# A change to a kernel

A Trainium2 kernel in raw Bass. Each change is traced through the code before it is run; then its result is given, and at the end why.

## The inputs

From the reference program:

~~~python
kernel_name = 'mk_cond_resid_d2_seqx_r8_51c48e'
~~~

The reference program's inputs, by name, type and shape:

~~~text
x: float32 [128, 32, 512]
itok_B_78_3631: int32 [128]
itok_B_6_15: int32 [128]
L0_cond_log_dt: float32 [32]
L0_cond_C: float32 [32, 64, 2]
L0_cond_log_A_real: float32 [32, 64]
L0_cond_A_imag: float32 [32, 64]
L0_cond_D: float32 [32]
L1_cond_base_weight: float32 [512, 512]
L1_cond_base_bias: float32 [512]
L1_cond_lora_A_w: float32 [32, 16, 512]
L1_cond_lora_B_w: float32 [32, 512, 16]
~~~

## The kernel

This version passes the check below. Lines that stand in the diff are not repeated here, as marked.

~~~python
import math
from contextlib import ExitStack
import concourse.bass as bass
from concourse import mybir
F32 = mybir.dt.float32
F32R = mybir.dt.float32r
I32 = mybir.dt.int32
ALU = mybir.AluOpType
ACT = mybir.ActivationFunctionType
P = 128
NB, NH, L = 128, 32, 512
NS = 64
LC = L // P
AD, R = 32, 16
NA, NC = 16, 32
BT = P // NH
NT = NB // BT
BR = BT * R
PAD = P + L
# ... lines 20 to 32 stand in the diff
            return ctx.enter_context(nc.sbuf_tensor(name, shape, dt))
        def pb(name, shape):
            return ctx.enter_context(nc.psum_tensor(name, shape, F32))
        def sem(name):
# ... lines 37 to 70 stand in the diff
        eye = sb("eye", [P, P])
        a_raw = sb("a_raw", [P, AD, LC * R])
# ... lines 73 to 95 stand in the diff
        xt_landed = [sem(f"xt_landed{s}") for s in range(TS)]
# ... lines 97 to 137 stand in the diff
                    sp.dma_start(b_raw[R * q:R * (q + 1), s, :],
                                 b_rows[bass.ds(i * R, R), :]).then_inc(b_landed[s], 16)
            def load_x_tile(t, s):
                sp.dma_start(x_t[:, s, :], x_tile[t]).then_inc(xt_landed[s], 16)
            def store(t, s):
                sp.wait_ge(o_done, t + 1)
# ... lines 144 to 149 stand in the diff
                sp.wait_ge(xlo_done, t + (1 - TS))
                load_x_tile(t, t % TS)
            with sp.Fori(1, NT // BS) as lap:
                for s in range(BS):
                    t = lap * BS + s
                    sp.wait_ge(bhi_done, t + (1 - BS))
                    sp.wait_ge(blo_done, t + (1 - BS))
                    load_b(t, s)
                    sp.wait_ge(xlo_done, t + (1 - TS))
                    load_x_tile(t, s % TS)
                    store(t - BS, s)
            for s in range(OS):
                store(NT - OS + s, s)
            for s in range(OS):
                sp.wait_ge(stored[s], 16 * (NT // OS))
        @block.gpsimd
        def _(pool):
            steps = [0]
            def link(ins):
# ... lines 169 to 201 stand in the diff
            pool.wait_ge(w_hi_done, 1)
            pool.wait_ge(w_eye, LC)
# ... lines 204 to 217 stand in the diff
            with pool.Fori(1, NT // TS) as lap:
                for s in range(TS):
                    pool.wait_ge(h_done, lap * TS + (s + 1 - TS))
                    gather(lap * TS + s, s)
# ... lines 222 to 257 stand in the diff
                    act.wait_ge(base_done, t + (1 - TS))
                act.activation(x_hi[:, s % TS, :, :].rearrange("p c n -> p (c n)"), x_t[:, s % TS, :],
                               ACT.Copy).then_inc(xhi_done, 1)
            def tile_b(t, s, lap, first):
                act.wait_ge(b_landed[s % BS], 16 * BT * (lap + 1))
# ... lines 263 to 273 stand in the diff
                tile_in(t, t, t < TS)
                tile_h(t - 1, t - 1, t - 1 < TS)
                tile_b(t, t, 0, t < TS)
            with act.Fori(1, NT // BS) as lap:
                for s in range(BS):
                    t = lap * BS + s
                    tile_in(t, s, False)
                    tile_h(t - 1, s + BS - 1, False)
                    tile_b(t, s, lap, False)
            tile_h(NT - 1, BS - 1, False)
        @block.vector
        def _(dve):
            steps = [0]
            def link(ins):
                steps[0] += 1
# ... lines 289 to 387 stand in the diff
                V.tensor_tensor(xt, xt, z_all[:, :, bass.ds(t * BT, BT), :].rearrange("p c b h -> p c (b h)"),
                                ALU.add).then_inc(x1_done, 1)
            def tile_in(t, s, first):
                dve.wait_ge(xhi_done, t + 1)
                if not first:
                    dve.wait_ge(base_done, t + (1 - TS))
                V.tensor_tensor(x_lo[:, s % TS, :, :].rearrange("p c n -> p (c n)"), x_t[:, s % TS, :],
                                x_hi[:, s % TS, :, :].rearrange("p c n -> p (c n)").bitcast(F32),
                                ALU.subtract).then_inc(xlo_done, 1)
            def tile_b(t, s, first):
                dve.wait_ge(bhi_done, t + 1)
                if not first:
                    dve.wait_ge(y_done, t + (1 - TS))
                V.tensor_tensor(b_hl[BR:P, s % TS, :], b_raw[:, s % BS, :],
# ... lines 402 to 410 stand in the diff
                                h_hi[0:BR, s % TS, :].bitcast(F32), ALU.subtract).then_inc(hlo_done, 1)
            def tile_out(t, s, lap, first):
                dve.wait_ge(y_done, t + 1)
                if not first:
# ... lines 415 to 421 stand in the diff
                last = isinstance(t, int) and t >= NT
                if not isinstance(t, int) or t >= 2:
                    tile_out(t - 2, s - 2, lap if s >= 2 else lap - 1, out_free)
                if not last:
                    tile_x1(t, s, lap * (OS // TS) + s // TS)
                    tile_in(t, s, free)
                if not isinstance(t, int) or 1 <= t <= NT:
                    tile_h(t - 1, s - 1, isinstance(t, int) and t - 1 < TS)
                if not last:
                    tile_b(t, s, free)
            for s in range(OS):
                step(s, s, 0, s < TS, True)
            for s in range(2):
                step(OS + s, s, 1, False, True)
            for s in range(2, OS):
                step(OS + s, s, 1, False, False)
            with dve.Fori(2, NT // OS) as lap:
                for s in range(OS):
                    step(lap * OS + s, s, lap, False, False)
            for s in range(2):
# ... lines 442 to 476 stand in the diff
                    pe.wait_ge(o_done, t + (1 - TS))
                terms = [(c, x, w) for c in range(LC) for x, w in ((x_hi, w_hi), (x_hi, w_lo), (x_lo, w_hi))]
                for n, (c, x, w) in enumerate(terms):
                    last = nc.tensor.matmul(y_ps[:, s, :], x[:, s, c, :], w[:, c, :], start=(n == 0), stop=False)
# ... lines 481 to 491 stand in the diff
                tile(t, t, True)
            with pe.Fori(1, NT // TS) as lap:
                for s in range(TS):
                    tile(lap * TS + s, s, False)
def kernel(**inputs):
    import numpy as np
    import concourse.bacc as bacc
    from concourse.bass_utils import run_bass_kernel_spmd
    g = {k: np.asarray(v) for k, v in inputs.items()}
    def both(a):
        return np.concatenate([a.T, a.T], axis=0)
# ... lines 503 to 519 stand in the diff
        "bias": g["L1_cond_base_bias"].reshape(1, L),
        "a_t": g["L1_cond_lora_A_w"].reshape(AD, R, LC, P).transpose(3, 0, 2, 1).reshape(P, AD, LC * R),
        "b_rows": g["L1_cond_lora_B_w"].transpose(0, 2, 1).reshape(AD * R, L),
    }
    arrays = {k: np.ascontiguousarray(v) for k, v in arrays.items()}
    nc = bacc.Bacc("TRN2", target_bir_lowering=False, num_devices=1)
    args = [nc.dram_tensor(k, a.shape, mybir.dt.from_np(a.dtype), kind="ExternalInput").ap()
            for k, a in arrays.items()]
    args.append(nc.dram_tensor("out", (NB * NH, L), F32, kind="ExternalOutput").ap())
    build(nc, *args)
    r = run_bass_kernel_spmd(nc, [arrays], core_ids=[0])
    return r.results[0]["out"].reshape(NB, NH, L)
~~~

## The check

Each version is built for the chip and then run in the instruction-level simulator with its race detector on. The run must end, and the outputs must be finite and agree with the reference within bounds. A version can fail by a data race, a semaphore race, a deadlock, NaN or inf, wrong values, a read of memory that it has not written, or a refusal by the build. The simulator fills memory that was never written with NaN and refuses most reads of bytes that still belong to an earlier tile.

## Change 1, to the kernel above

~~~diff
--- before.py
+++ after.py
@@ -20,13 +20,23 @@
 assert NA * NC == L and 2 * NS == P
 TWO_PI_HI = 6.28125
 TWO_PI_LO = 2 * math.pi - TWO_PI_HI
+PI = 3.1415925
 ROUND = 1.5 * 2.0 ** 23
+G = 8
+NG = NH // G
+NF = 2 * NA + NC
+LOG2_E = 1 / math.log(2)
+LN2_HI = 0.693359375
+LN2_LO = math.log(2) - LN2_HI
 XS = 4
-ZS = 2
+CS = 2
+ZS = 4
+KS = 2
 TS = 2
-BS = 4
-OS = 4
-def build(nc, x_conv, x_tile, params, phases, d_row, length, ids_row, w_t, bias, a_t, b_rows, out):
+BS = XS
+OS = XS
+assert TS == CS
+def build(nc, x_conv, x_tile, params, table, d_row, length, ids_row, w_t, bias, a_t, b_rows, out):
     ctx = ExitStack()
     with ctx:
         def sb(name, shape, dt=F32):
@@ -37,34 +47,39 @@
             return ctx.enter_context(nc.semaphore(name))
         k_pad = nc.dram_tensor("k_pad", (NH, PAD), F32, kind="Internal").ap()
         par = sb("par", [P, 5, NH])
-        ph = sb("ph", [P, 3, 4])
+        tab = sb("tab", [P, 3, NF])
         dt = sb("dt", [P, NH])
         ea = sb("ea", [P, NH])
         zr = sb("zr", [P, NH])
         zi = sb("zi", [P, NH])
-        sm = sb("sm", [P, 16, NH])
-        li = sb("li", [P, NA + NC], I32)
-        lf = sb("lf", [P, NA + NC])
-        TA, TC = NH * NA, NH * NC
-        gg = sb("gg", [P, NH, NA])
-        g2 = sb("g2", [P, NH, NA])
-        ee = sb("ee", [P, NH, NC])
-        k_sb = sb("k_sb", [NA, NH, NC])
-        d_at = sb("d_at", [NA, NH])
+        ez = sb("ez", [P, NH])
+        ex = sb("ex", [P, 4, NH])
+        ex_i = sb("ex_i", [P, NH], I32)
+        an = sb("an", [P, 2, 2, NH])
+        cs = sb("cs", [P, 2, NH])
+        sm = sb("sm", [P, 10, NH])
+        mag = sb("mag", [P, NH, NA + NC])
+        ang = sb("ang", [P, G, NF])
+        trn = sb("trn", [P, G, NF])
+        red = sb("red", [P, G, NF])
+        sines = sb("sines", [P, G, NF])
+        gg = sb("gg", [P, KS, G, NA])
+        g2 = sb("g2", [P, G, NA])
+        ee = sb("ee", [P, KS, G, NC])
+        k_sb = sb("k_sb", [NA, KS, G * NC])
+        d_sb = sb("d_sb", [1, NH * NC])
+        row0 = sb("row0", [1, NA])
         zero = sb("zero", [NH, P])
         pos = sb("pos", [P, LC, NB], I32)
         len_sb = sb("len_sb", [P, NB], I32)
         mask = sb("mask", [P, LC, NB])
         x_in = sb("x_in", [P, XS, L])
         strip = sb("strip", [P, XS, L])
+        xc_hi = sb("xc_hi", [P, CS, L], F32R)
+        xc_lo = sb("xc_lo", [P, CS, L], F32R)
+        s_hi = sb("s_hi", [P, CS, L], F32R)
+        s_lo = sb("s_lo", [P, CS, L], F32R)
         z_all = sb("z_all", [P, LC, NB, NH])
-        scratch = z_all[:, :, :, :].rearrange("p c b h -> p (c b h)")
-        mag = scratch[:, 0:TA + TC].rearrange("p (h a) -> p h a", h=NH)
-        ang = scratch[:, TA + TC:2 * (TA + TC)]
-        o = 2 * (TA + TC)
-        red = scratch[:, o:o + 2 * TA + TC]
-        o += 2 * TA + TC
-        trn = scratch[:, o:o + 2 * TA + TC]
         w_sb = sb("w_sb", [P, LC, L])
         w_hi = sb("w_hi", [P, LC, L], F32R)
         w_lo = sb("w_lo", [P, LC, L], F32R)
@@ -73,23 +88,25 @@
         a_hl = sb("a_hl", [P, AD, 2, LC * R], F32R)
         ids = sb("ids", [1, NB], I32)
         id_f = sb("id_f", [1, 2, NB])
-        ag = sb("ag", [P, TS, 2, LC, 2, BT, R], F32R)
-        own = sb("own", [P, BT, NH])
+        ag = sb("ag", [P, TS, LC, 2, BT, R], F32R)
+        own = sb("own", [BR, BT, NH])
         bias_sb = sb("bias_sb", [P, L])
         x_t = sb("x_t", [P, TS, L])
-        x_hi = sb("x_hi", [P, TS, LC, P], F32R)
-        x_lo = sb("x_lo", [P, TS, LC, P], F32R)
-        b_raw = sb("b_raw", [BR, BS, L])
+        x_hi = xc_hi[:, :, :].rearrange("p s (c n) -> p s c n", c=LC)
+        x_lo = xc_lo[:, :, :].rearrange("p s (c n) -> p s c n", c=LC)
+        b_raw = x_in[0:BR, :, :]
+        o_sb = strip
         b_hl = sb("b_hl", [P, TS, L], F32R)
-        h_m = sb("h_m", [P, TS, P])
+        h_b = sb("h_b", [BR, TS, P])
+        h_s = sb("h_s", [BR, TS, P])
+        h_m = sb("h_m", [BR, TS, P])
         h_hi = sb("h_hi", [P, TS, P], F32R)
         h_lo = sb("h_lo", [BR, TS, P], F32R)
-        o_sb = sb("o_sb", [P, OS, L])
-        k_ps = pb("k_ps", [P, 2, L])
+        k_ps = pb("k_ps", [P, KS, L])
         z_ps = pb("z_ps", [P, ZS, L])
         y_ps = pb("y_ps", [P, TS, L])
-        h_ps = pb("h_ps", [P, TS, L])
-        par_in, phase_in, d_in, len_in, ids_in = (sem(n) for n in ("par_in", "phase_in", "d_in", "len_in", "ids_in"))
+        h_ps = z_ps
+        par_in, table_in, d_in, len_in, ids_in = (sem(n) for n in ("par_in", "table_in", "d_in", "len_in", "ids_in"))
         w_in, a_in, bias_in = sem("w_in"), sem("a_in"), sem("bias_in")
         x_landed = [sem(f"x_landed{s}") for s in range(XS)]
         strip_landed = [sem(f"strip_landed{s}") for s in range(XS)]
@@ -97,41 +114,58 @@
         b_landed = [sem(f"b_landed{s}") for s in range(BS)]
         stored = [sem(f"stored{s}") for s in range(OS)]
         k_stored, pad_stored = sem("k_stored"), sem("pad_stored")
-        pool_step, dve_step, act_step = sem("pool_step"), sem("dve_step"), sem("act_step")
-        counters, exps0, z_ready = sem("counters"), sem("exps0"), sem("z_ready")
-        mags, exps1, reduced, sines = sem("mags"), sem("exps1"), sem("reduced"), sem("sines")
-        turn_ready = sem("turn_ready")
-        factors, k_done, k_ready, zeroed = sem("factors"), sem("k_done"), sem("k_ready"), sem("zeroed")
-        mask_ready, conv_done, x1_done = sem("mask_ready"), sem("conv_done"), sem("x1_done")
-        z_masked = sem("z_masked")
+        pool_step, dve_step = sem("pool_step"), sem("dve_step")
+        pos_ready, zeroed, ea_ready, zr_ready, ez_ready = (
+            sem(n) for n in ("pos_ready", "zeroed", "ea_ready", "zr_ready", "ez_ready"))
+        den_ready, exponents, mags, angle_ready, cs_ready, ct_ready = (
+            sem(n) for n in ("den_ready", "exponents", "mags", "angle_ready", "cs_ready", "ct_ready"))
+        reduced, sines_ready, factors, k_done, k_copied = (
+            sem(n) for n in ("reduced", "sines_ready", "factors", "k_done", "k_copied"))
+        conv_done, z_masked = sem("conv_done"), sem("z_masked")
+        x1_done = sem("x1_done")
+        xc_hi_done, xc_lo_done, s_hi_done, s_lo_done = (
+            sem(n) for n in ("xc_hi_done", "xc_lo_done", "s_hi_done", "s_lo_done"))
         w_eye, w_hi_done, w_split = sem("w_eye"), sem("w_hi_done"), sem("w_split")
         a_hi_done, a_split, ids_ready, own_ready = sem("a_hi_done"), sem("a_split"), sem("ids_ready"), sem("own_ready")
         gathered = sem("gathered")
         xhi_done, xlo_done, bhi_done, blo_done = sem("xhi_done"), sem("xlo_done"), sem("bhi_done"), sem("blo_done")
-        h_done, hm_done, hhi_done, hlo_done = sem("h_done"), sem("hm_done"), sem("hhi_done"), sem("hlo_done")
+        h_done, hb_done, hs_done, hm_done, hhi_done, hlo_done = (
+            sem(n) for n in ("h_done", "hb_done", "hs_done", "hm_done", "hhi_done", "hlo_done"))
         base_done, y_done, o_done = sem("base_done"), sem("y_done"), sem("o_done")
         block = ctx.enter_context(nc.Block())
         @block.sync
         def _(sp):
             sp.dma_start(par[:, :, :], params).then_inc(par_in, 16)
-            sp.dma_start(ph[:, :, :], phases).then_inc(phase_in, 16)
+            sp.dma_start(tab[:, :, :], table).then_inc(table_in, 16)
+            sp.dma_start(d_sb[:, :], d_row).then_inc(d_in, 16)
             sp.dma_start(ids[:, :], ids_row).then_inc(ids_in, 16)
-            sp.wait_ge(zeroed, 2)
-            sp.dma_start(d_at[0:1, :], d_row).then_inc(d_in, 16)
+            sp.wait_ge(zeroed, 1)
             sp.dma_start(k_pad[:, 0:P], zero[:, :]).then_inc(pad_stored, 16)
             sp.dma_start(len_sb[:, :], length.to_broadcast((P, NB))).then_inc(len_in, 16)
             def load_x(h, s):
                 sp.dma_start(x_in[:, s, :], x_conv[h]).then_inc(x_landed[s], 16)
+            def load_strip(h, s):
+                row = k_pad[bass.ds(h, 1), 1:1 + L]
+                src = bass.AP(tensor=row.tensor, offset=row.offset, ap=[[1, P], [1, L]])
+                sp.dma_start(strip[:, s, :], src).then_inc(strip_landed[s], 16)
             for s in range(XS):
                 load_x(s, s)
+            sp.dma_start(a_raw[:, :, :], a_t).then_inc(a_in, 16)
             sp.dma_start(w_sb[:, :, :], w_t).then_inc(w_in, 16)
-            sp.dma_start(a_raw[:, :, :], a_t).then_inc(a_in, 16)
             sp.dma_start(bias_sb[:, :], bias.to_broadcast((P, L))).then_inc(bias_in, 16)
+            sp.wait_ge(pad_stored, 16)
+            sp.wait_ge(k_stored, 16)
+            for s in range(XS):
+                load_strip(s, s)
             with sp.Fori(1, NH // XS) as lap:
+                sp.wait_ge(k_stored, lap * 8 + 16)
                 for s in range(XS):
-                    sp.wait_ge(conv_done, lap * XS + (s + 1 - XS))
-                    load_x(lap * XS + s, s)
-            sp.wait_ge(ids_ready, 4)
+                    h = lap * XS + s
+                    sp.wait_ge(xc_lo_done, h + (1 - XS))
+                    load_x(h, s)
+                    sp.wait_ge(s_lo_done, h + (1 - XS))
+                    load_strip(h, s)
+            sp.wait_ge(ids_ready, 1)
             def load_b(t, s):
                 for q in range(BT):
                     i = sp.value_load(ids[0:1, bass.ds(t * BT + q, 1)], min_val=0, max_val=AD - 1)
@@ -144,6 +178,7 @@
                 sp.dma_start(out[bass.ds(t * P, P), :], o_sb[:, s, :]).then_inc(stored[s], 16)
             for t in range(TS):
                 load_x_tile(t, t)
+            sp.wait_ge(xc_lo_done, NH)
             for t in range(BS):
                 load_b(t, t)
             for t in range(TS, BS):
@@ -169,33 +204,63 @@
                 steps[0] += 1
                 ins.then_inc(pool_step, 1)
                 pool.wait_ge(pool_step, steps[0])
-            nc.gpsimd.iota(li[:, 0:NA], pattern=[[NC, NA]], base=0, channel_multiplier=0)
-            nc.gpsimd.iota(li[:, NA:NA + NC], pattern=[[1, NC]], base=0,
-                           channel_multiplier=0).then_inc(counters, 1)
-            nc.gpsimd.memset(d_at[:, :], 0.0).then_inc(zeroed, 1)
-            nc.gpsimd.memset(zero[:, :], 0.0).then_inc(zeroed, 1)
-            pool.wait_ge(turn_ready, 1)
-            pool.wait_ge(z_ready, 1)
-            nc.gpsimd.tensor_tensor(mag[:, :, :], zr[:, :].unsqueeze(2).to_broadcast((P, NH, NA + NC)),
-                                    lf[:, :].unsqueeze(1).to_broadcast((P, NH, NA + NC)),
-                                    ALU.mult).then_inc(mags, 1)
-            nc.gpsimd.iota(pos[:, :, :], pattern=[[P, LC], [0, NB]], base=0,
-                           channel_multiplier=1).then_inc(counters, 1)
-            link(nc.gpsimd.memset(eye[:, :], 0.0))
-            link(nc.gpsimd.affine_select(out=eye[:, :], in_=eye[:, :], compare_op=ALU.not_equal, fill=1.0,
-                                         base=0, pattern=[[-1, P]], channel_multiplier=1))
-            link(nc.gpsimd.memset(own[:, :, :], 1.0))
-            for o in (0, BR):
-                half = own[o:o + BR, :, :]
-                link(nc.gpsimd.affine_select(out=half, in_=half, compare_op=ALU.is_ge, fill=0.0, base=0,
-                                             pattern=[[-R, BT], [0, NH]], channel_multiplier=1))
-                nc.gpsimd.affine_select(out=half, in_=half, compare_op=ALU.is_ge, fill=0.0, base=R - 1,
-                                        pattern=[[R, BT], [0, NH]], channel_multiplier=-1).then_inc(own_ready, 1)
-                pool.wait_ge(own_ready, 1 + o // BR)
+            g = nc.gpsimd
+            link(g.memset(zero[:, :], 0.0))
+            g.memset(row0[:, :], 0.0).then_inc(zeroed, 1)
+            pool.wait_ge(zeroed, 1)
+            g.memset(row0[:, 0:1], 1.0).then_inc(zeroed, 1)
+            g.iota(pos[:, :, :], pattern=[[P, LC], [0, NB]], base=0, channel_multiplier=1).then_inc(pos_ready, 1)
+            link(g.memset(eye[:, :], 0.0))
+            link(g.affine_select(out=eye[:, :], in_=eye[:, :], compare_op=ALU.not_equal, fill=1.0,
+                                 base=0, pattern=[[-1, P]], channel_multiplier=1))
+            link(g.memset(own[:, :, :], 1.0))
+            link(g.affine_select(out=own[:, :, :], in_=own[:, :, :], compare_op=ALU.is_ge, fill=0.0, base=0,
+                                 pattern=[[-R, BT], [0, NH]], channel_multiplier=1))
+            g.affine_select(out=own[:, :, :], in_=own[:, :, :], compare_op=ALU.is_ge, fill=0.0, base=R - 1,
+                            pattern=[[R, BT], [0, NH]], channel_multiplier=-1).then_inc(own_ready, 1)
+            pool.wait_ge(own_ready, 1)
+            pool.wait_ge(table_in, 16)
+            pool.wait_ge(zr_ready, 1)
+            g.tensor_tensor(mag[:, :, :], zr[:, :].unsqueeze(2).to_broadcast((P, NH, NA + NC)),
+                            tab[:, 0, NA:NF].unsqueeze(1).to_broadcast((P, NH, NA + NC)),
+                            ALU.mult).then_inc(exponents, 1)
+            pool.wait_ge(exponents, 1)
+            nr, ni, t1, t2, qr, qi = (sm[:, k, :] for k in range(6))
+            den, cr, ci = sm[:, 6, :], sm[:, 7, :], sm[:, 8, :]
+            ai, c_re, c_im = par[:, 1, :], par[:, 2, :], par[:, 3, :]
+            pool.wait_ge(ez_ready, 1)
+            pool.wait_ge(cs_ready, 1)
+            pool.wait_ge(den_ready, 1)
+            link(g.tensor_tensor(nr, ez[:, :], cs[:, 0, :], ALU.mult))
+            link(g.tensor_scalar(nr, nr, -1.0, 2.0, ALU.add, ALU.mult))
+            link(g.tensor_tensor(ni, ez[:, :], cs[:, 1, :], ALU.mult))
+            link(g.tensor_scalar(ni, ni, 2.0, None, ALU.mult))
+            link(g.tensor_tensor(t1, nr, ea[:, :], ALU.mult))
+            link(g.tensor_tensor(t2, ni, ai, ALU.mult))
+            link(g.tensor_tensor(t2, t2, t1, ALU.subtract))
+            link(g.tensor_tensor(qr, t2, den, ALU.mult))
+            link(g.tensor_tensor(t1, ni, ea[:, :], ALU.mult))
+            link(g.tensor_tensor(t2, nr, ai, ALU.mult))
+            link(g.tensor_tensor(t2, t2, t1, ALU.add))
+            link(g.tensor_tensor(qi, t2, den, ALU.mult))
+            link(g.tensor_tensor(t1, c_re, qr, ALU.mult))
+            link(g.tensor_tensor(t2, c_im, qi, ALU.mult))
+            link(g.tensor_tensor(cr, t1, t2, ALU.add))
+            link(g.tensor_tensor(t1, c_re, qi, ALU.mult))
+            link(g.tensor_tensor(t2, c_im, qr, ALU.mult))
+            g.tensor_tensor(ci, t2, t1, ALU.subtract).then_inc(ct_ready, 1)
+            pool.wait_ge(ct_ready, 1)
+            pool.wait_ge(ids_in, 16)
+            link(g.tensor_scalar(id_f[:, 0, :], ids[:, :], 0.0, float(AD), ALU.is_lt, ALU.mult))
+            link(g.tensor_tensor(id_f[:, 1, :], ids[:, :], id_f[:, 0, :], ALU.add))
+            link(g.tensor_scalar(id_f[:, 0, :], id_f[:, 1, :], 0.0, float(AD - 1), ALU.max, ALU.min))
+            g.tensor_copy(ids[:, :], id_f[:, 0, :]).then_inc(ids_ready, 1)
+            pool.wait_ge(ids_ready, 1)
             pool.wait_ge(w_in, 16)
             for c in range(LC):
                 d = w_sb[:, c, c * P:(c + 1) * P]
-                nc.gpsimd.tensor_tensor(d, d, eye[:, :], ALU.add).then_inc(w_eye, 1)
+                g.tensor_tensor(d, d, eye[:, :], ALU.add).then_inc(w_eye, 1)
+            pool.wait_ge(w_eye, LC)
             pool.wait_ge(a_hi_done, 1)
             nc.gpsimd.tensor_tensor(a_hl[:, :, 1, :], a_raw[:, :, :], a_hl[:, :, 0, :].bitcast(F32),
                                     ALU.subtract).then_inc(a_split, 1)
@@ -204,14 +269,18 @@
             nc.gpsimd.tensor_tensor(w_lo[:, :, :], w_sb[:, :, :], w_hi[:, :, :].bitcast(F32),
                                     ALU.subtract).then_inc(w_split, 1)
             pool.wait_ge(a_split, 1)
-            pool.wait_ge(ids_ready, 4)
+            def split_x(h, s):
+                pool.wait_ge(xc_hi_done, h + 1)
+                g.tensor_tensor(xc_lo[:, s % CS, :], x_in[:, s, :], xc_hi[:, s % CS, :].bitcast(F32),
+                                ALU.subtract).then_inc(xc_lo_done, 1)
+            with pool.Fori(0, NH // XS) as lap:
+                for s in range(XS):
+                    split_x(lap * XS + s, s)
             def gather(t, s):
                 for q in range(BT):
                     i = pool.value_load(ids[0:1, bass.ds(t * BT + q, 1)], min_val=0, max_val=AD - 1)
-                    src = a_hl[:, bass.ds(i, 1), :, :].bitcast(F32).rearrange("p o e (c r) -> p (o e c) r", c=LC)
-                    for d in range(2):
-                        last = nc.gpsimd.tensor_copy(
-                            ag[:, s, :, :, d, q, :].rearrange("p e c r -> p (e c) r"), src)
+                    src = a_hl[:, bass.ds(i, 1), :, :].bitcast(F32).rearrange("p o e (c r) -> p (o e) c r", c=LC)
+                    last = g.tensor_copy(ag[:, s, :, :, q, :].rearrange("p c e r -> p e c r"), src)
                 last.then_inc(gathered, 1)
             for t in range(TS):
                 gather(t, t)
@@ -222,36 +291,50 @@
         @block.scalar
         def _(act):
             act.wait_ge(par_in, 16)
-            nc.scalar.activation(dt[:, :], par[:, 4, :], ACT.Exp).then_inc(exps0, 1)
-            nc.scalar.activation(ea[:, :], par[:, 0, :], ACT.Exp).then_inc(exps0, 1)
-            act.wait_ge(z_ready, 1)
-            nc.scalar.activation(sm[:, 0, :], zr[:, :], ACT.Exp).then_inc(exps1, 1)
-            act.wait_ge(mags, 1)
-            nc.scalar.activation(mag[:, :, :], mag[:, :, :], ACT.Exp).then_inc(exps1, 1)
-            act.wait_ge(phase_in, 16)
-            act.wait_ge(reduced, 1)
-            nc.scalar.activation(sm[:, 1:3, :], sm[:, 3:5, :], ACT.Sin).then_inc(sines, 1)
-            for n, (o, e) in enumerate(((0, TA), (TA, 2 * TA), (2 * TA, 2 * TA + TC))):
-                act.wait_ge(reduced, n + 2)
-                nc.scalar.activation(trn[:, o:e], red[:, o:e], ACT.Sin, bias=ph[:, n, 0:1]).then_inc(sines, 1)
-            def load_strip(h, s):
-                row = k_pad[bass.ds(h, 1), 1:1 + L]
-                src = bass.AP(tensor=row.tensor, offset=row.offset, ap=[[1, P], [1, L]])
-                act.dma_start(strip[:, s, :], src).then_inc(strip_landed[s], 16)
+            nc.scalar.activation(ea[:, :], par[:, 0, :], ACT.Exp).then_inc(ea_ready, 1)
+            act.wait_ge(exponents, 1)
+            nc.scalar.activation(mag[:, :, :], mag[:, :, :], ACT.Exp).then_inc(mags, 1)
+            act.wait_ge(angle_ready, 1)
+            nc.scalar.activation(cs[:, :, :], an[:, 0, :, :], ACT.Sin).then_inc(cs_ready, 1)
+            def group_sines(k):
+                act.wait_ge(reduced, k + 1)
+                nc.scalar.activation(sines[:, :, :], red[:, :, :], ACT.Sin).then_inc(sines_ready, 1)
+            def group_store(k):
+                s = k % KS
+                act.wait_ge(k_done, k + 1)
+                if k >= KS:
+                    act.wait_ge(k_stored, 16 * (k - 1))
+                nc.scalar.activation(k_sb[:, s, :], k_ps[0:NA, s, 0:G * NC], ACT.Copy).then_inc(k_copied, 1)
+                act.wait_ge(k_copied, k + 1)
+                if k >= 1:
+                    act.wait_ge(k_stored, 16 * k)
+                act.dma_start(k_pad[k * G:(k + 1) * G, P:PAD].rearrange("h (a c) -> a h c", a=NA),
+                              k_sb[:, s, :].rearrange("a (h c) -> a h c", c=NC)).then_inc(k_stored, 16)
+            def split(h, s, lap, first):
+                act.wait_ge(x_landed[s], 16 * (lap + 1))
+                if not first:
+                    act.wait_ge(conv_done, h + (1 - CS))
+                act.activation(xc_hi[:, s % CS, :], x_in[:, s, :], ACT.Copy).then_inc(xc_hi_done, 1)
+                act.wait_ge(strip_landed[s], 16 * (lap + 1))
+                act.activation(s_hi[:, s % CS, :], strip[:, s, :], ACT.Copy).then_inc(s_hi_done, 1)
+            group_sines(0)
             act.wait_ge(a_in, 16)
             nc.scalar.activation(a_hl[:, :, 0, :], a_raw[:, :, :], ACT.Copy).then_inc(a_hi_done, 1)
+            group_store(0)
+            group_sines(1)
             act.wait_ge(w_eye, LC)
             nc.scalar.activation(w_hi[:, :, :], w_sb[:, :, :], ACT.Copy).then_inc(w_hi_done, 1)
-            act.wait_ge(k_ready, 2)
-            act.dma_start(k_pad[:, P:PAD].rearrange("h (a c) -> a h c", a=NA), k_sb[:, :, :]).then_inc(k_stored, 16)
-            act.wait_ge(k_stored, 16)
-            act.wait_ge(pad_stored, 16)
-            for s in range(XS):
-                load_strip(s, s)
-            with act.Fori(1, NH // XS) as lap:
+            group_store(1)
+            for h in range(2 * G):
+                split(h, h % XS, h // XS, h < CS)
+                k, i = h // G + 2, h % G
+                if i == 4:
+                    group_sines(k)
+                if i == 7:
+                    group_store(k)
+            with act.Fori(2 * G // XS, NH // XS) as lap:
                 for s in range(XS):
-                    act.wait_ge(conv_done, lap * XS + (s + 1 - XS))
-                    load_strip(lap * XS + s, s)
+                    split(lap * XS + s, s, lap, False)
             def tile_in(t, s, first):
                 act.wait_ge(x1_done, t + 1)
                 if not first:
@@ -263,11 +346,16 @@
                 if not first:
                     act.wait_ge(y_done, t + (1 - TS))
                 act.activation(b_hl[0:BR, s % TS, :], b_raw[:, s % BS, :], ACT.Copy).then_inc(bhi_done, 1)
+            def tile_hb(t, s):
+                act.wait_ge(h_done, t + 1)
+                act.activation(h_b[:, s % TS, :], h_ps[BR:P, s % TS, 0:P], ACT.Copy).then_inc(hb_done, 1)
             def tile_h(t, s, first):
+                tile_hb(t, s)
                 act.wait_ge(hm_done, t + 1)
                 if not first:
                     act.wait_ge(y_done, t + (1 - TS))
-                act.activation(h_hi[:, s % TS, :], h_m[:, s % TS, :], ACT.Copy).then_inc(hhi_done, 1)
+                for o in (0, BR):
+                    act.activation(h_hi[o:o + BR, s % TS, :], h_m[:, s % TS, :], ACT.Copy).then_inc(hhi_done, 1)
             tile_in(0, 0, True)
             tile_b(0, 0, 0, True)
             for t in range(1, BS):
@@ -289,99 +377,109 @@
                 ins.then_inc(dve_step, 1)
                 dve.wait_ge(dve_step, steps[0])
             V = nc.vector
-            dve.wait_ge(counters, 1)
-            V.tensor_copy(lf[:, :], li[:, :]).then_inc(turn_ready, 1)
+            def exp(dst, x):
+                c, k, r, q = (ex[:, n, :] for n in range(4))
+                link(V.tensor_scalar(c, x, -87.3, 88.0, ALU.max, ALU.min))
+                link(V.tensor_scalar(k, c, LOG2_E, ROUND, ALU.mult, ALU.add))
+                link(V.tensor_scalar(k, k, -ROUND, None, ALU.add))
+                link(V.scalar_tensor_tensor(r, k, -LN2_HI, c, ALU.mult, ALU.add))
+                link(V.scalar_tensor_tensor(r, k, -LN2_LO, r, ALU.mult, ALU.add))
+                link(V.tensor_scalar(ex_i[:, :], k, 127.0, 2.0 ** 23, ALU.add, ALU.mult))
+                link(V.tensor_scalar(q, r, 1 / 5040, None, ALU.mult))
+                for n in range(6, 0, -1):
+                    link(V.scalar_tensor_tensor(q, q, 1 / math.factorial(n), r, ALU.add, ALU.mult))
+                return V.scalar_tensor_tensor(dst, q, 1.0, ex_i[:, :].bitcast(F32), ALU.add, ALU.mult)
             dve.wait_ge(par_in, 16)
-            dve.wait_ge(exps0, 2)
-            V.scalar_tensor_tensor(zr[:, :], ea[:, :], -1.0, dt[:, :], ALU.mult, ALU.mult).then_inc(z_ready, 1)
+            link(exp(dt[:, :], par[:, 4, :]))
+            dve.wait_ge(ea_ready, 1)
+            V.scalar_tensor_tensor(zr[:, :], ea[:, :], -1.0, dt[:, :], ALU.mult, ALU.mult).then_inc(zr_ready, 1)
             link(V.tensor_tensor(zi[:, :], par[:, 1, :], dt[:, :], ALU.mult))
-            dve.wait_ge(turn_ready, 1)
-            V.tensor_tensor(ang[:, 0:TA].rearrange("p (h a) -> p h a", a=NA),
-                            zi[:, :].unsqueeze(2).to_broadcast((P, NH, NA)),
-                            lf[:, 0:NA].unsqueeze(1).to_broadcast((P, NH, NA)), ALU.mult).then_inc(dve_step, 1)
-            link(V.tensor_tensor(ang[:, TA:TA + TC].rearrange("p (h a) -> p h a", a=NC),
-                                 zi[:, :].unsqueeze(2).to_broadcast((P, NH, NC)),
-                                 lf[:, NA:NA + NC].unsqueeze(1).to_broadcast((P, NH, NC)), ALU.mult))
-            steps[0] += 1
+            for n, turns in ((0, 0.25), (1, 0.0)):
+                V.tensor_scalar(an[:, 1, n, :], zi[:, :], 1 / (2 * math.pi), turns, ALU.mult,
+                                ALU.add).then_inc(dve_step, 1)
+            steps[0] += 2
             dve.wait_ge(dve_step, steps[0])
-            def reduce_angle(dst, tmp, src, phase, turns, lo, hi):
-                link(V.tensor_scalar(tmp, src, 1 / (2 * math.pi), turns, ALU.mult, ALU.add))
-                link(V.tensor_scalar(tmp, tmp, ROUND, -ROUND, ALU.add, ALU.add))
-                link(V.scalar_tensor_tensor(dst, tmp, -TWO_PI_HI, src, ALU.mult, ALU.add))
-                link(V.scalar_tensor_tensor(dst, tmp, -TWO_PI_LO, dst, ALU.mult, ALU.add))
-                return V.tensor_scalar(dst, dst, lo, hi, ALU.max, ALU.min)
-            PI = 3.1415925
-            link(reduce_angle(sm[:, 3, :], sm[:, 5, :], zi[:, :], 0.0, 0.0, -PI, PI))
-            link(reduce_angle(sm[:, 6, :], sm[:, 5, :], zi[:, :], 0.0, 0.25, -PI - math.pi / 2, PI - math.pi / 2))
-            link(V.tensor_scalar(sm[:, 4, :], sm[:, 6, :], math.pi / 2, PI, ALU.add, ALU.min))
-            V.tensor_scalar(sm[:, 4, :], sm[:, 4, :], -PI, None, ALU.max).then_inc(reduced, 1)
-            dve.wait_ge(phase_in, 16)
-            for n, (src, o) in enumerate(((ang[:, 0:TA], 0), (ang[:, 0:TA], TA), (ang[:, TA:TA + TC], 2 * TA))):
-                w = src.shape[1]
-                reduce_angle(red[:, o:o + w], trn[:, o:o + w], src, None, ph[:, n, 1:2],
-                             ph[:, n, 2:3], ph[:, n, 3:4]).then_inc(reduced, 1)
-            nr, ni, den, t1, t2, qr, qi = (sm[:, k, :] for k in (7, 8, 9, 10, 11, 12, 13))
-            cr, ci = sm[:, 14, :], sm[:, 15, :]
-            ai = par[:, 1, :]
-            dve.wait_ge(exps1, 1)
-            dve.wait_ge(sines, 1)
-            link(V.tensor_tensor(nr, sm[:, 0, :], sm[:, 2, :], ALU.mult))
-            link(V.tensor_scalar(nr, nr, -1.0, None, ALU.add))
-            link(V.tensor_tensor(ni, sm[:, 0, :], sm[:, 1, :], ALU.mult))
-            link(V.tensor_tensor(t1, ea[:, :], ea[:, :], ALU.mult))
-            link(V.tensor_tensor(t2, ai, ai, ALU.mult))
-            link(V.tensor_tensor(t1, t1, t2, ALU.add))
-            link(V.reciprocal(den, t1))
-            link(V.tensor_tensor(t1, nr, ea[:, :], ALU.mult))
-            link(V.tensor_tensor(t2, ni, ai, ALU.mult))
-            link(V.tensor_tensor(t2, t2, t1, ALU.subtract))
-            link(V.scalar_tensor_tensor(qr, t2, 2.0, den, ALU.mult, ALU.mult))
-            link(V.tensor_tensor(t1, ni, ea[:, :], ALU.mult))
-            link(V.tensor_tensor(t2, nr, ai, ALU.mult))
-            link(V.tensor_tensor(t2, t2, t1, ALU.add))
-            link(V.scalar_tensor_tensor(qi, t2, -2.0, den, ALU.mult, ALU.mult))
-            link(V.tensor_tensor(t1, par[:, 2, :], qr, ALU.mult))
-            link(V.tensor_tensor(t2, par[:, 3, :], qi, ALU.mult))
-            link(V.tensor_tensor(cr, t1, t2, ALU.subtract))
-            link(V.tensor_tensor(t1, par[:, 2, :], qi, ALU.mult))
-            link(V.tensor_tensor(t2, par[:, 3, :], qr, ALU.mult))
-            link(V.tensor_tensor(ci, t1, t2, ALU.add))
-            f1 = trn[:, 0:TA].rearrange("p (h a) -> p h a", a=NA)
-            f2 = trn[:, TA:2 * TA].rearrange("p (h a) -> p h a", a=NA)
-            fe = trn[:, 2 * TA:2 * TA + TC].rearrange("p (h a) -> p h a", a=NC)
-            dve.wait_ge(exps1, 2)
-            dve.wait_ge(sines, 3)
-            link(V.tensor_tensor(gg[:, :, :], f1, cr.unsqueeze(2).to_broadcast((P, NH, NA)), ALU.mult))
-            link(V.tensor_tensor(g2[:, :, :], f2, ci.unsqueeze(2).to_broadcast((P, NH, NA)), ALU.mult))
-            link(V.tensor_tensor(gg[:, :, :], gg[:, :, :], g2[:, :, :], ALU.add))
-            V.tensor_tensor(gg[:, :, :], gg[:, :, :], mag[:, :, 0:NA], ALU.mult).then_inc(factors, 1)
-            dve.wait_ge(sines, 4)
-            V.tensor_tensor(ee[:, :, :], fe, mag[:, :, NA:NA + NC], ALU.mult).then_inc(factors, 1)
-            dve.wait_ge(k_done, 1)
-            link(V.tensor_copy(k_sb[:, :, :], k_ps[0:NA, :, :].rearrange("p u (h c) -> p (u h) c", c=NC)))
-            k_0 = k_sb[:, :, 0]
-            dve.wait_ge(d_in, 16)
-            V.tensor_tensor(k_0, k_0, d_at[:, :], ALU.add).then_inc(k_ready, 2)
-            dve.wait_ge(ids_in, 16)
-            V.tensor_scalar(id_f[:, 0, :], ids[:, :], 0.0, float(AD), ALU.is_lt, ALU.mult).then_inc(ids_ready, 1)
-            dve.wait_ge(ids_ready, 1)
-            V.tensor_tensor(id_f[:, 1, :], ids[:, :], id_f[:, 0, :], ALU.add).then_inc(ids_ready, 1)
-            dve.wait_ge(ids_ready, 2)
-            V.tensor_scalar(id_f[:, 0, :], id_f[:, 1, :], 0.0, float(AD - 1), ALU.max, ALU.min).then_inc(ids_ready, 1)
-            dve.wait_ge(ids_ready, 3)
-            V.tensor_copy(ids[:, :], id_f[:, 0, :]).then_inc(ids_ready, 1)
-            dve.wait_ge(counters, 2)
-            dve.wait_ge(len_in, 16)
-            link(V.tensor_tensor(mask[:, :, :], pos[:, :, :],
-                                 len_sb[:, :].unsqueeze(1).to_broadcast((P, LC, NB)), ALU.is_lt))
+            turns, angle = an[:, 1, :, :], an[:, 0, :, :]
+            link(V.tensor_scalar(turns, turns, ROUND, -ROUND, ALU.add, ALU.add))
+            link(V.scalar_tensor_tensor(angle, turns, -TWO_PI_HI, zi[:, :].unsqueeze(1).to_broadcast((P, 2, NH)),
+                                        ALU.mult, ALU.add))
+            link(V.scalar_tensor_tensor(angle, turns, -TWO_PI_LO, angle, ALU.mult, ALU.add))
+            link(V.tensor_scalar(an[:, 0, 0, :], an[:, 0, 0, :], math.pi / 2, None, ALU.add))
+            V.tensor_scalar(angle, angle, -PI, PI, ALU.max, ALU.min).then_inc(angle_ready, 1)
+            dve.wait_ge(zr_ready, 1)
+            exp(ez[:, :], zr[:, :]).then_inc(ez_ready, 1)
+            ai, den = par[:, 1, :], sm[:, 6, :]
+            link(V.tensor_tensor(sm[:, 9, :], ea[:, :], ea[:, :], ALU.mult))
+            link(V.tensor_tensor(den, ai, ai, ALU.mult))
+            link(V.tensor_tensor(den, den, sm[:, 9, :], ALU.add))
+            V.reciprocal(den, den).then_inc(den_ready, 1)
+            cr, ci = sm[:, 7, :], sm[:, 8, :]
+            l_col = tab[:, 0, :].unsqueeze(1).to_broadcast((P, G, NF))
+            turn_col = tab[:, 1, :].unsqueeze(1).to_broadcast((P, G, NF))
+            phase_col = tab[:, 2, :].unsqueeze(1).to_broadcast((P, G, NF))
+            def group(k):
+                hs, s = slice(k * G, (k + 1) * G), k % KS
+                wide = lambda a, n: a[:, hs].unsqueeze(2).to_broadcast((P, G, n))
+                def angles():
+                    link(V.tensor_tensor(ang[:, :, :], wide(zi, NF), l_col, ALU.mult))
+                def whole_turns():
+                    link(V.scalar_tensor_tensor(trn[:, :, :], ang[:, :, :], 1 / (2 * math.pi), turn_col,
+                                                ALU.mult, ALU.add))
+                    link(V.tensor_scalar(trn[:, :, :], trn[:, :, :], ROUND, -ROUND, ALU.add, ALU.add))
+                def reduce_hi():
+                    if k:
+                        dve.wait_ge(sines_ready, k)
+                    link(V.scalar_tensor_tensor(red[:, :, :], trn[:, :, :], -TWO_PI_HI, ang[:, :, :],
+                                                ALU.mult, ALU.add))
+                def reduce_lo():
+                    link(V.scalar_tensor_tensor(red[:, :, :], trn[:, :, :], -TWO_PI_LO, red[:, :, :],
+                                                ALU.mult, ALU.add))
+                def bound():
+                    link(V.tensor_tensor(red[:, :, :], red[:, :, :], phase_col, ALU.add))
+                    V.tensor_scalar(red[:, :, :], red[:, :, :], -PI, PI, ALU.max, ALU.min).then_inc(reduced, 1)
+                def multiply():
+                    dve.wait_ge(ct_ready, 1)
+                    dve.wait_ge(sines_ready, k + 1)
+                    if k >= KS:
+                        dve.wait_ge(k_done, k + 1 - KS)
+                    link(V.tensor_tensor(gg[:, s, :, :], sines[:, :, 0:NA], wide(cr, NA), ALU.mult))
+                    link(V.tensor_tensor(g2[:, :, :], sines[:, :, NA:2 * NA], wide(ci, NA), ALU.mult))
+                    link(V.tensor_tensor(gg[:, s, :, :], gg[:, s, :, :], g2[:, :, :], ALU.add))
+                def scale():
+                    dve.wait_ge(mags, 1)
+                    V.tensor_tensor(gg[:, s, :, :], gg[:, s, :, :], mag[:, hs, 0:NA], ALU.mult).then_inc(factors, 1)
+                    V.tensor_tensor(ee[:, s, :, :], sines[:, :, 2 * NA:NF], mag[:, hs, NA:NA + NC],
+                                    ALU.mult).then_inc(factors, 1)
+                return [angles, whole_turns, reduce_hi, reduce_lo, bound, multiply, scale]
+            dve.wait_ge(table_in, 16)
+            for k in range(2):
+                for do in group(k):
+                    do()
+                if k == 0:
+                    dve.wait_ge(pos_ready, 1)
+                    dve.wait_ge(len_in, 16)
+                    link(V.tensor_tensor(mask[:, :, :], pos[:, :, :],
+                                         len_sb[:, :].unsqueeze(1).to_broadcast((P, LC, NB)), ALU.is_lt))
             m2 = mask[:, :, :].rearrange("p c b -> p (c b)")
+            def split(h, s):
+                dve.wait_ge(s_hi_done, h + 1)
+                V.tensor_tensor(s_lo[:, s % CS, :], strip[:, s, :], s_hi[:, s % CS, :].bitcast(F32),
+                                ALU.subtract).then_inc(s_lo_done, 1)
             def head(h, s):
                 dve.wait_ge(conv_done, h + 1)
                 V.tensor_tensor(z_all[:, :, :, bass.ds(h, 1)].rearrange("p c b o -> p (c b o)"),
                                 z_ps[:, s % ZS, :], m2, ALU.mult).then_inc(z_masked, 1)
-            with dve.Fori(0, NH // ZS) as lap:
-                for s in range(ZS):
-                    head(lap * ZS + s, s)
+            for h in range(2 * G):
+                split(h, h % XS)
+                if h:
+                    head(h - 1, h - 1)
+                if h % G < 7:
+                    group(h // G + 2)[h % G]()
+            with dve.Fori(2 * G // XS, NH // XS) as lap:
+                for s in range(XS):
+                    split(lap * XS + s, s)
+                    head(lap * XS + s - 1, s - 1)
+            head(NH - 1, NH - 1)
             def tile_x1(t, s, lap):
                 dve.wait_ge(xt_landed[s % TS], 16 * (lap + 1))
                 xt = x_t[:, s % TS, :].rearrange("p (c n) -> p c n", c=LC)
@@ -402,9 +500,13 @@
                                 b_hl[0:BR, s % TS, :].bitcast(F32), ALU.subtract).then_inc(blo_done, 1)
             def tile_h(t, s, first):
                 dve.wait_ge(h_done, t + 1)
-                V.tensor_tensor(h_m[:, s % TS, :], h_ps[:, s % TS, 0:P],
+                dve.wait_ge(hb_done, t + 1)
+                V.tensor_tensor(h_s[:, s % TS, :], h_ps[0:BR, s % TS, 0:P], h_b[:, s % TS, :],
+                                ALU.add).then_inc(hs_done, 1)
+                dve.wait_ge(hs_done, t + 1)
+                V.tensor_tensor(h_m[:, s % TS, :], h_s[:, s % TS, :],
                                 own[:, :, :].rearrange("p b h -> p (b h)"), ALU.mult).then_inc(hm_done, 1)
-                dve.wait_ge(hhi_done, t + 1)
+                dve.wait_ge(hhi_done, 2 * t + 2)
                 if not first:
                     dve.wait_ge(y_done, t + (1 - TS))
                 V.tensor_tensor(h_lo[:, s % TS, :], h_m[0:BR, s % TS, :],
@@ -415,7 +517,7 @@
                     dve.wait_ge(stored[s % OS], 16 * lap)
                 V.tensor_tensor(o_sb[:, s % OS, :], y_ps[:, s % TS, :], bias_sb[:, :],
                                 ALU.add).then_inc(o_done, 1)
-            dve.wait_ge(own_ready, 2)
+            dve.wait_ge(own_ready, 1)
             dve.wait_ge(bias_in, 16)
             dve.wait_ge(z_masked, NH)
             def step(t, s, lap, free, out_free):
@@ -442,35 +544,48 @@
                 step(NT + s, s, NT // OS, False, False)
         @block.tensor
         def _(pe):
-            pe.wait_ge(factors, 2)
-            for h in range(NH):
-                u, o = divmod(h * NC, L)
-                last = nc.tensor.matmul(k_ps[0:NA, u, o:o + NC], gg[:, h, :], ee[:, h, :], start=True, stop=True)
-            last.then_inc(k_done, 1)
-            def head(s, lap, evacuated):
-                pe.wait_ge(x_landed[s], 16 * (lap + 1))
-                pe.wait_ge(strip_landed[s], 16 * (lap + 1))
-                if evacuated is not None:
-                    pe.wait_ge(z_masked, evacuated)
-                for m in range(LC):
-                    last = nc.tensor.matmul(z_ps[:, s % ZS, m * P:L], strip[:, s, m * P:(m + 1) * P], x_in[:, s, 0:L - m * P],
-                                            start=(m == 0), stop=(m == LC - 1))
+            pe.wait_ge(d_in, 16)
+            pe.wait_ge(zeroed, 2)
+            def group(k):
+                s = k % KS
+                pe.wait_ge(factors, 2 * (k + 1))
+                if k >= KS:
+                    pe.wait_ge(k_copied, k + 1 - KS)
+                nc.tensor.matmul(k_ps[0:NA, s, 0:G * NC], row0[:, :], d_sb[:, k * G * NC:(k + 1) * G * NC],
+                                 start=True, stop=False)
+                for i in range(G):
+                    last = nc.tensor.matmul(k_ps[0:NA, s, i * NC:(i + 1) * NC], gg[:, s, i, :], ee[:, s, i, :],
+                                            start=False, stop=(i == G - 1))
+                last.then_inc(k_done, 1)
+            def head(h, s, first):
+                pe.wait_ge(xc_lo_done, h + 1)
+                pe.wait_ge(s_lo_done, h + 1)
+                if not first:
+                    pe.wait_ge(z_masked, h + (1 - ZS))
+                terms = [(m, t, x) for m in range(LC) for t, x in ((s_hi, xc_hi), (s_hi, xc_lo), (s_lo, xc_hi))]
+                for n, (m, t, x) in enumerate(terms):
+                    last = nc.tensor.matmul(z_ps[:, s % ZS, m * P:L], t[:, s % CS, m * P:(m + 1) * P],
+                                            x[:, s % CS, 0:L - m * P], start=(n == 0), stop=(n == len(terms) - 1))
                 last.then_inc(conv_done, 1)
-            for s in range(XS):
-                head(s, 0, s + 1 - ZS if s >= ZS else None)
-            with pe.Fori(1, NH // XS) as lap:
+            group(0)
+            group(1)
+            for h in range(2 * G):
+                head(h, h % XS, h < ZS)
+                if h % G == 6:
+                    group(h // G + 2)
+            with pe.Fori(2 * G // XS, NH // XS) as lap:
                 for s in range(XS):
-                    head(s, lap, lap * XS + (s + 1 - ZS))
+                    head(lap * XS + s, s, False)
             def tile(t, s, first):
                 s %= TS
                 pe.wait_ge(gathered, t + 1)
                 pe.wait_ge(xhi_done, t + 1)
                 pe.wait_ge(xlo_done, t + 1)
                 if not first:
-                    pe.wait_ge(hm_done, t + (1 - TS))
-                terms = [(c, a, x) for c in range(LC) for a, x in ((0, x_hi), (0, x_lo), (1, x_hi))]
-                for n, (c, a, x) in enumerate(terms):
-                    last = nc.tensor.matmul(h_ps[:, s, 0:P], ag[:, s, a, c, :, :, :].rearrange("p d b r -> p (d b r)"),
+                    pe.wait_ge(hs_done, t + (1 - TS))
+                terms = [(c, x) for c in range(LC) for x in (x_hi, x_lo)]
+                for n, (c, x) in enumerate(terms):
+                    last = nc.tensor.matmul(h_ps[:, s, 0:P], ag[:, s, c, :, :, :].rearrange("p e b r -> p (e b r)"),
                                             x[:, s, c, :], start=(n == 0), stop=(n == len(terms) - 1))
                 last.then_inc(h_done, 1)
                 if not first:
@@ -481,11 +596,12 @@
                 last.then_inc(base_done, 1)
                 pe.wait_ge(bhi_done, t + 1)
                 pe.wait_ge(blo_done, t + 1)
-                pe.wait_ge(hhi_done, t + 1)
+                pe.wait_ge(hhi_done, 2 * t + 2)
                 pe.wait_ge(hlo_done, t + 1)
                 nc.tensor.matmul(y_ps[:, s, :], h_hi[:, s, :], b_hl[:, s, :], start=False, stop=False)
                 nc.tensor.matmul(y_ps[:, s, :], h_lo[:, s, :], b_hl[0:BR, s, :],
                                  start=False, stop=True).then_inc(y_done, 1)
+            pe.wait_ge(z_masked, NH)
             pe.wait_ge(w_hi_done, 1)
             pe.wait_ge(w_split, 1)
             for t in range(TS):
@@ -503,17 +619,20 @@
     c = g["L0_cond_C"]
     params = np.stack([both(g["L0_cond_log_A_real"]), both(g["L0_cond_A_imag"]), both(c[..., 0]), both(c[..., 1]),
                        np.broadcast_to(g["L0_cond_log_dt"][None, :], (P, NH))], axis=1)
-    pi, top = math.pi, 3.1415925
-    phases = np.zeros((P, 3, 4), np.float32)
-    for half, angles in enumerate(((pi / 2, pi, pi / 2), (0.0, pi / 2, pi))):
-        for n, a in enumerate(angles):
-            phases[half * NS:(half + 1) * NS, n] = (a, a / (2 * pi), -top - a, top - a)
+    table = np.zeros((P, 3, NF), np.float32)
+    table[:, 0] = np.concatenate([NC * np.arange(NA), NC * np.arange(NA), np.arange(NC)])
+    for half, phases in enumerate(((0.25, 0.5, 0.25), (0.0, 0.25, 0.5))):
+        turns = np.repeat(phases, (NA, NA, NC))
+        table[half * NS:(half + 1) * NS, 1] = turns
+        table[half * NS:(half + 1) * NS, 2] = 2 * math.pi * turns
+    d_row = np.zeros((NH, NC), g["L0_cond_D"].dtype)
+    d_row[:, 0] = g["L0_cond_D"]
     arrays = {
         "x_conv": g["x"].transpose(1, 2, 0).reshape(NH, LC, P, NB).transpose(0, 2, 1, 3)[:, ::-1].reshape(NH, P, L),
         "x_tile": g["x"].reshape(NT, P, LC, P).transpose(0, 3, 2, 1).reshape(NT, P, L),
         "params": params,
-        "phases": phases,
-        "d_row": g["L0_cond_D"].reshape(1, NH),
+        "table": table,
+        "d_row": d_row.reshape(1, NH * NC),
         "length": g["itok_B_78_3631"].reshape(1, NB),
         "ids_row": g["itok_B_6_15"].reshape(1, NB),
         "w_t": g["L1_cond_base_weight"].T.reshape(LC, P, L).transpose(1, 0, 2),
~~~

### Trace

**1. Hunks.**
- Constants: G=8, NG=4, NF=64; XS=4, CS=2, ZS=4, KS=2, TS=2; BS=OS=4.
- Buffers: scratch views of `z_all` go; `tab`, `ex`, `an`, `cs`, `sines`, `d_sb`, `row0`, `xc_*`, `s_*`, `h_b`, `h_s` come. `x_hi`/`x_lo` alias `xc_hi`/`xc_lo`, `b_raw` aliases `x_in`, `o_sb` aliases `strip`, `h_ps` aliases `z_ps`.
- Semaphores: `k_stored` now counts group stores, and split and stage counters are new.
- Sync queue: strips are loaded here, behind `k_stored`; `load_b` waits for `xc_lo_done`.
- GpSimd: constants, coefficients, ids, weight split, `split_x`, one-copy gather.
- ScalarE: sines and `group_store` per group, `split`, `tile_hb`, two `h_hi` copies.
- VectorE: polynomial `exp`, angle reduction per group, `split`/`head`, `h_s`.
- TensorE: a D-row matmul plus eight per group, three-term convolution, new h terms.
- Host: `table`, padded `d_row`.

**2. Space.** PSUM: `k_ps` 2 + `z_ps` 4 + `y_ps` 2 = 8 banks, all that exist. SBUF per partition: small setup tiles 4736 B, `mag` 6144, four angle tiles 8192, `gg`/`g2`/`ee`/`k_sb` 5632, `d_sb`/`row0`/`zero` 4672, `pos`/`len_sb`/`mask` 4608, `x_in`+`strip` 16384, `xc_*`+`s_*` 16384, `z_all` 65536, the w tiles 24576, `eye`+a tiles 25088, ids 1536, `ag`+`own` 4608, `bias_sb`+`x_t`+`b_hl` 10240, h tiles 5120. Total 203456 B against about 212992 usable. It fits with over 9 KB spare.

**3. Startup order.** The DVE `exp(dt)` is linked, then `ea_ready` is waited for, then `zr` is written with `zr_ready`. GpSimd waits for `table_in` and `zr_ready` before `mag`, and ScalarE waits for `exponents`. The coefficient block waits for `ez_ready`, `cs_ready` and `den_ready`. It writes `sm` rows 0-5, 7 and 8 only, while DVE writes 6 and 9. `row0` gets 0, then `pool.wait_ge(zeroed, 1)`, then 1.0; PE waits for `zeroed` 2 and `d_in` 16. No unwritten read is found here.

**4. Group pipeline.** Can sines of group k+1 overwrite `sines` while DVE still reads them? For group k+1 ScalarE waits for `reduced` k+2, which is raised after many linked DVE steps following `scale` of group k. DVE is strict FIFO, and a later step's completion has been waited for, so the reads are over. `red` is guarded by `dve.wait_ge(sines_ready, k)`. `gg`/`ee` slots wait for `k_done` k-1, and PE waits for `k_copied` k-1. In the k bank the D-row matmul with `start=True` covers all 256 columns, and the eight following ones add to disjoint 32-column pieces with `start=False`. That yields K plus D at column 0 of each head.

**5. Stores of k.** `group_store` is called with 0 and 1 up front, then inside `for h in range(2 * G)` at i=7: h=7 gives k=2, h=15 gives k=3. Each issues one DMA with `.then_inc(k_stored, 16)` and first waits for `k_stored` 16k, so the increments are serialised: 16, 32, 48, 64. No other printed increment of `k_stored` exists. Its final value is 64.

**6. Strip loads on the sync queue.** The prologue waits for 16 and loads heads 0-3, which belong to group 0. Partition p reads row offsets 1+p up to 1+127+511=639, inside PAD=640. The loop is `with sp.Fori(1, NH // XS) as lap:` with 32/4=8, so laps 1 to 7. The end is exclusive: passing loops such as `Fori(1, NT // BS)` with `t = lap * BS + s` depend on that, and an inclusive end would only raise the count further.

The wait is `sp.wait_ge(k_stored, lap * 8 + 16)`:
- lap 1 (heads 4-7): 24, met by store 1; group 0 has landed.
- lap 2 (heads 8-11): 32, groups 0-1 landed.
- lap 3: 40, met by store 2.
- lap 4 (heads 16-19): 48, group 2 landed.
- lap 5: 56, met by store 3.
- lap 6 (heads 24-27): 64, group 3 landed.
- lap 7 (heads 28-31): 72.

Is 24 a hazard, being a partial DMA count? The Trainium skill's DMA page says only the full count proves landing. At 24 the first DMA's 16 are all in, because store 1 was issued after `k_stored` reached 16, and lap 1 reads only group 0 bytes. The bytes that lap 1 reads have landed by then; whether the partial count 24 is a hazard of its own stays open here.

**7. The value 72.** Four stores give 64, and 72 would need a fifth. The sync queue stops at lap 7 before `load_x(28, 0)`. ScalarE in its own lap 7 waits for `x_landed[0]` at 128, which has only 112. Without `xc_hi_done` 29, GpSimd stops in `split_x`; DVE stops at `s_hi_done` 29; PE stops at `xc_lo_done` 29. Nothing can release any of them.

**8. Are laps 1 to 6 reachable?** Store 1 needs `group_sines(1)` and `w_eye`, whose w load is issued before the strip waits. Store 2 sits after `split(7)`, whose strip is loaded in lap 1; PE issues group 2 after head 6, and DVE scales it at h=6 after `split(6)`. Store 3 sits after `split(15)`, loaded in lap 3, which needs 48, given at h=7. There is no earlier cycle.

**9. Races before the stop.** `x_in` is refilled after `xc_lo_done` h-3; GpSimd's split follows ScalarE's copy through `xc_hi_done`, and PE no longer reads `x_in`. `strip` is refilled after `s_lo_done` h-3. `xc_hi`/`s_hi` reuse waits for `conv_done` h-1 on ScalarE; the `xc_lo` and `s_lo` writers inherit that through `xc_hi_done` and `s_hi_done`. `z_ps` bank h%4 is rewritten after `z_masked` h-3, so DVE and PE stay on different banks. These buffer reuses are closed.

**10. Tile phase.** `h_ps` reuse is ordered by `pe.wait_ge(z_masked, NH)`, and `b_raw` by `xc_lo_done` NH. ScalarE and DVE reads of one h bank are ordered by `hb_done`. Two `hhi_done` increments per tile match `2 * t + 2`. The shapes agree: 2·4·16=128 columns. This phase is never reached.

**11. Forecast.** The unreachable wait of 72 on `k_stored` is certain on every schedule, with no earlier race or build refusal found. A deadlock is expected, with the sync queue in lap 7 and the other engines waiting for head 28.

Verdict before the run: it deadlocks (chance of passing: 3 in 100).

### Result

The version was refused by the build.

~~~text
AssertionError: tensor_tensor on nc.gpsimd: add with in0 dt.int32, in1 dt.float32 and out dt.float32 has no Pool-engine datapath: with a floating-point out the Pool engine runs only pow, or add, subtract and mult on floating-point inputs (neuron-cc: NCC_IBIR766 "the Pool engine only supports pow/add/subtract/mult for float TensorTensor", or NCC_IXCG966 / NCC_IXCG083 when in0 is a 32- or 64-bit integer); use nc.vector.tensor_tensor
  line 648, in kernel: build(nc, *args)
  line 200, in build: @block.gpsimd
  line 255, in _: link(g.tensor_tensor(id_f[:, 1, :], ids[:, :], id_f[:, 0, :], ALU.add))
~~~

## Trying a fix

The build stops at line 255, `link(g.tensor_tensor(id_f[:, 1, :], ids[:, :], id_f[:, 0, :], ALU.add))`. There `ids` is the int32 in0, while `id_f` is float32 as in1 and out. The Pool engine has no path for that mix. The change set it off by moving this add from VectorE to GpSimd. A repair can convert `ids` before the add; a `tensor_copy` into `id_f[:, 1, :]` keeps the work on GpSimd. The refusal hides the fault of steps 6 and 7: `lap * 8 + 16` asks for 72 in lap 7, but four stores give 64. Heads of lap n need `16 * (n // 2 + 1)`, so laps 6 and 7 both need 64, and no rising line fits. A Python loop supplies those values. The other printed GpSimd `tensor_tensor` calls take float operands.

~~~diff
--- before.py
+++ after.py
@@ -158,6 +158,6 @@
             for s in range(XS):
                 load_strip(s, s)
-            with sp.Fori(1, NH // XS) as lap:
-                sp.wait_ge(k_stored, lap * 8 + 16)
+            for lap in range(1, NH // XS):
+                sp.wait_ge(k_stored, 16 * (lap * XS // G + 1))
                 for s in range(XS):
                     h = lap * XS + s
@@ -253,5 +253,6 @@
             pool.wait_ge(ids_in, 16)
             link(g.tensor_scalar(id_f[:, 0, :], ids[:, :], 0.0, float(AD), ALU.is_lt, ALU.mult))
-            link(g.tensor_tensor(id_f[:, 1, :], ids[:, :], id_f[:, 0, :], ALU.add))
+            link(g.tensor_copy(id_f[:, 1, :], ids[:, :]))
+            link(g.tensor_tensor(id_f[:, 1, :], id_f[:, 1, :], id_f[:, 0, :], ALU.add))
             link(g.tensor_scalar(id_f[:, 0, :], id_f[:, 1, :], 0.0, float(AD - 1), ALU.max, ALU.min))
             g.tensor_copy(ids[:, :], id_f[:, 0, :]).then_inc(ids_ready, 1)
~~~

The add now has float operands only, and `link` orders the new copy before it. The unrolled strip laps wait for 16, 32, 32, 48, 48, 64 and 64, each the full count of its group's store and each reachable. Python integers serve `load_x` and `load_strip` as in the prologue. The remaining risk is that the ScalarE, VectorE and TensorE blocks follow the refused line, so another refusal or a race there may still show. Chance of passing: 73 in 100.

The patched version passed the check.

The run confirms that the build accepts the float add; the patched version was not run on a chip. The patch cures the fault and keeps the id arithmetic on GpSimd. Converting `ids` is one repair and not the only one: the message itself names `nc.vector.tensor_tensor`, which leaves the add on VectorE. The int32 comparison that stayed in `tensor_scalar` passed as well. The unrolled strip loop gives up the `Fori`, and its waits passed together with the add; no run tested either hunk alone, nor the wait for 72 by itself.

## Why change 1 failed

The deciding rule is the builder's: with a floating-point output, a Pool `tensor_tensor` may not add when in0 is a 32- or 64-bit integer. Before the change the same operands stood in `V.tensor_tensor(id_f[:, 1, :], ids[:, :], id_f[:, 0, :], ALU.add)`. VectorE protected them, since the Trainium skill's VectorE page says that integer operands are converted. The rule is applied while `@block.gpsimd` is being built, so no schedule plays any part.

On a chip. The build refuses this version, so no program exists and nothing reaches a chip.

The trace in hindsight. Step 1 filed the work under "ids", step 3 stopped at the coefficient block, and no step examined the four id lines. Step 11's "no earlier race or build refusal found" therefore assumed their operands legal on Pool. The removed `V.tensor_tensor(...)` beside the added `g.tensor_tensor(...)`, with `ids` declared `I32`, showed an engine move with mixed dtypes. A build refusal also comes before any deadlock in the simulator.

Step 8 also misstates one wait: lap 3 needs 3 * 8 + 16 = 40, as step 6 says, not 48. Store 2 meets it either way, so step 8's "no earlier cycle" stands.

The recount supports the main totals: 203456 bytes, and in lap 7 a wait for 72 against four stores of 16 = 64. That deadlock was not run, because the build stopped first, but the printed arithmetic of steps 6 and 7 holds. The patched version does not have it, since its largest wait on `k_stored` in the strip loop is 64.

To carry over. When a `tensor_tensor` moves from VectorE to GpSimd, write down the dtype of each input and of the output: with a floating-point output, Pool does not run add, subtract and mult when in0 is a 32- or 64-bit integer, so, for example, copy such an input to float32 first or leave the operation on VectorE.
